# Narrower matmuls and vector updates in the block-inverse merge and in the q/k length sums, with one-time zeroing of two PSUM banks

A Trainium2 kernel in raw Bass, reviewed for correctness before it was run.

## The reference

~~~python
import numpy as np
import jax
import jax.numpy as jnp
def _softmax(x, axis=-1):
    return jax.nn.softmax(x, axis=axis)
def _gelu(x):
    return jax.nn.gelu(x, approximate=True)
def _silu(x):
    return jax.nn.silu(x)
def _sigmoid(x):
    return jax.nn.sigmoid(x)
def _layernorm(x, axis=-1, eps=1e-05):
    m = jnp.mean(x, axis=axis, keepdims=True)
    v = jnp.var(x, axis=axis, keepdims=True)
    return (x - m) / jnp.sqrt(v + eps)
def _scatter_add(tgt, idx, src, axis=0):
    return tgt.at[idx].add(src)
def _segment_sum(src, seg, n):
    return jax.ops.segment_sum(src, seg, n)
kernel_name = 'mk_seq_preln_d2_jaxref_r8_d94889'
def setup_inputs(seed: int=0):
    np.random.seed(seed)
    _w = jnp.asarray
    def _L0_attn_setup():
        import jax, jax.numpy as jnp
        import numpy as np
        B, T, D = (2, 512, 128)
        H, DK, DV, K = (16, 64, 128, 4)
        EPS = 1e-06
        def _causal_conv_silu(x, w):
            Kw = w.shape[1]
            xp = jnp.pad(x, ((0, 0), (Kw - 1, 0), (0, 0)))
            y = sum((w[:, j] * xp[:, j:j + x.shape[1], :] for j in range(Kw)))
            return jax.nn.silu(y)
        def _l2_norm(x, eps=EPS):
            n = jnp.sqrt(jnp.sum(x * x, axis=-1, keepdims=True))
            return x / jnp.maximum(n, eps)
        def _rms_norm(x, eps=EPS):
            x32 = x.astype(jnp.float32)
            ms = jnp.mean(x32 * x32, axis=-1, keepdims=True)
            return x32 * jax.lax.rsqrt(ms + eps)
        def _gdn_recurrence(q, k, v, alpha, beta):
            def step(S, inp):
                q_t, k_t, v_t, a_t, b_t = inp
                kS = jnp.einsum('bhd,bhdv->bhv', k_t, S)
                kkS = jnp.einsum('bhd,bhv->bhdv', k_t, kS)
                S = a_t[..., None, None] * (S - b_t[..., None, None] * kkS) + jnp.einsum('bhd,bhv->bhdv', k_t, v_t)
                o_t = jnp.einsum('bhdv,bhd->bhv', S, q_t)
                return (S, o_t)
            S0 = jnp.zeros((q.shape[0], H, DK, DV), dtype=jnp.float32)
            tm = lambda a: jnp.moveaxis(a, 1, 0)
            S, o = jax.lax.scan(step, S0, (tm(q), tm(k), tm(v), tm(alpha), tm(beta)))
            return (jnp.moveaxis(o, 0, 1), S)
        key = jax.random.key(seed)
        ks = jax.random.split(key, 13)
        s = lambda d: 1.0 / np.sqrt(d)
        inp = {'x': jax.random.normal(ks[0], (B, T, D), dtype=jnp.float32), 'Wq': jax.random.normal(ks[1], (H * DK, D), dtype=jnp.float32) * s(D), 'Wk': jax.random.normal(ks[2], (H * DK, D), dtype=jnp.float32) * s(D), 'Wv': jax.random.normal(ks[3], (H * DV, D), dtype=jnp.float32) * s(D), 'Wb': jax.random.normal(ks[4], (H, D), dtype=jnp.float32) * s(D), 'Wa': jax.random.normal(ks[5], (H, D), dtype=jnp.float32) * s(D), 'A_log': jax.random.normal(ks[6], (H,), dtype=jnp.float32) * 0.5, 'dt_bias': jax.random.normal(ks[7], (H,), dtype=jnp.float32) * 0.5, 'Wo': jax.random.normal(ks[8], (D, H * DV), dtype=jnp.float32) * s(H * DV), 'conv_q': jax.random.normal(ks[9], (H * DK, K), dtype=jnp.float32) * s(K), 'conv_k': jax.random.normal(ks[10], (H * DK, K), dtype=jnp.float32) * s(K), 'conv_v': jax.random.normal(ks[11], (H * DV, K), dtype=jnp.float32) * s(K)}
        return inp
    _L0_attn_in = _L0_attn_setup()
    def _L0_ffn_setup():
        import jax, jax.numpy as jnp
        import numpy as np
        key = jax.random.key(seed)
        kx, kw = jax.random.split(key)
        x = jax.random.normal(kx, (32, 512, 128), dtype=jnp.float32)
        weight = jax.random.normal(kw, (128, 128), dtype=jnp.float32) * 0.01
        return {'x': x, 'weight': weight}
    _L0_ffn_in = _L0_ffn_setup()
    def _L1_attn_setup():
        import jax, jax.numpy as jnp
        import numpy as np
        B, S, DIN, DIM = (1, 512, 128, 128)
        NH, NKV = (16, 4)
        HD = DIM // NH
        GS = NH // NKV
        key = jax.random.key(seed)
        ks = jax.random.split(key, 5)
        def w(k, shape, fan_in):
            return jax.random.normal(k, shape, jnp.float32) * fan_in ** (-0.5)
        return {'x': jax.random.normal(ks[0], (B, S, DIN), jnp.float32), 'wq': w(ks[1], (DIM, DIN), DIN), 'wk': w(ks[2], (NKV * HD, DIN), DIN), 'wv': w(ks[3], (NKV * HD, DIN), DIN), 'wo': w(ks[4], (DIM, DIM), DIM)}
    _L1_attn_in = _L1_attn_setup()
    def _L1_ffn_setup():
        import jax, jax.numpy as jnp
        import numpy as np
        B, L, D, E, K, DFF = (2, 256, 128, 8, 2, 512)
        key = jax.random.key(seed)
        kx, kr, kg, ku, kd = jax.random.split(key, 5)
        scale = 0.02
        return {'x': jax.random.normal(kx, (B, L, D), dtype=jnp.float32), 'Wr': jax.random.normal(kr, (E, D), dtype=jnp.float32) * scale, 'Wg': jax.random.normal(kg, (E, DFF, D), dtype=jnp.float32) * scale, 'Wu': jax.random.normal(ku, (E, DFF, D), dtype=jnp.float32) * scale, 'Wd': jax.random.normal(kd, (E, D, DFF), dtype=jnp.float32) * scale}
    _L1_ffn_in = _L1_ffn_setup()
    _d = {'L0_attn_x': _L0_attn_in['x'], 'L0_attn_Wq': _L0_attn_in['Wq'], 'L0_attn_Wk': _L0_attn_in['Wk'], 'L0_attn_Wv': _L0_attn_in['Wv'], 'L0_attn_Wb': _L0_attn_in['Wb'], 'L0_attn_Wa': _L0_attn_in['Wa'], 'L0_attn_A_log': _L0_attn_in['A_log'], 'L0_attn_dt_bias': _L0_attn_in['dt_bias'], 'L0_attn_Wo': _L0_attn_in['Wo'], 'L0_attn_conv_q': _L0_attn_in['conv_q'], 'L0_attn_conv_k': _L0_attn_in['conv_k'], 'L0_attn_conv_v': _L0_attn_in['conv_v'], 'L0_ffn_weight': _L0_ffn_in['weight'], 'L1_attn_wq': _L1_attn_in['wq'], 'L1_attn_wk': _L1_attn_in['wk'], 'L1_attn_wv': _L1_attn_in['wv'], 'L1_attn_wo': _L1_attn_in['wo'], 'L1_ffn_Wr': _L1_ffn_in['Wr'], 'L1_ffn_Wg': _L1_ffn_in['Wg'], 'L1_ffn_Wu': _L1_ffn_in['Wu'], 'L1_ffn_Wd': _L1_ffn_in['Wd']}
    _x0 = _d['L0_attn_x']
    _d['L0_attn_x'] = jax.random.normal(jax.random.fold_in(jax.random.key(seed), 1), (8, 256, 128), dtype=_x0.dtype)
    del _x0
    return _d
def reference(L0_attn_x, L0_attn_Wq, L0_attn_Wk, L0_attn_Wv, L0_attn_Wb, L0_attn_Wa, L0_attn_A_log, L0_attn_dt_bias, L0_attn_Wo, L0_attn_conv_q, L0_attn_conv_k, L0_attn_conv_v, L0_ffn_weight, L1_attn_wq, L1_attn_wk, L1_attn_wv, L1_attn_wo, L1_ffn_Wr, L1_ffn_Wg, L1_ffn_Wu, L1_ffn_Wd):
    def _L0_attn_ref(x, Wq, Wk, Wv, Wb, Wa, A_log, dt_bias, Wo, conv_q, conv_k, conv_v):
        import jax, jax.numpy as jnp
        import numpy as np
        B, T, D = (2, 512, 128)
        H, DK, DV, K = (16, 64, 128, 4)
        EPS = 1e-06
        def _causal_conv_silu(x, w):
            Kw = w.shape[1]
            xp = jnp.pad(x, ((0, 0), (Kw - 1, 0), (0, 0)))
            y = sum((w[:, j] * xp[:, j:j + x.shape[1], :] for j in range(Kw)))
            return jax.nn.silu(y)
        def _l2_norm(x, eps=EPS):
            n = jnp.sqrt(jnp.sum(x * x, axis=-1, keepdims=True))
            return x / jnp.maximum(n, eps)
        def _rms_norm(x, eps=EPS):
            x32 = x.astype(jnp.float32)
            ms = jnp.mean(x32 * x32, axis=-1, keepdims=True)
            return x32 * jax.lax.rsqrt(ms + eps)
        def _gdn_recurrence(q, k, v, alpha, beta):
            def step(S, inp):
                q_t, k_t, v_t, a_t, b_t = inp
                kS = jnp.einsum('bhd,bhdv->bhv', k_t, S)
                kkS = jnp.einsum('bhd,bhv->bhdv', k_t, kS)
                S = a_t[..., None, None] * (S - b_t[..., None, None] * kkS) + jnp.einsum('bhd,bhv->bhdv', k_t, v_t)
                o_t = jnp.einsum('bhdv,bhd->bhv', S, q_t)
                return (S, o_t)
            S0 = jnp.zeros((q.shape[0], H, DK, DV), dtype=jnp.float32)
            tm = lambda a: jnp.moveaxis(a, 1, 0)
            S, o = jax.lax.scan(step, S0, (tm(q), tm(k), tm(v), tm(alpha), tm(beta)))
            return (jnp.moveaxis(o, 0, 1), S)
        Bx, Tx = (x.shape[0], x.shape[1])
        q = _causal_conv_silu(x @ Wq.T, conv_q).reshape(Bx, Tx, H, DK)
        k = _causal_conv_silu(x @ Wk.T, conv_k).reshape(Bx, Tx, H, DK)
        v = _causal_conv_silu(x @ Wv.T, conv_v).reshape(Bx, Tx, H, DV)
        q = _l2_norm(q)
        k = _l2_norm(k)
        a_lin = (x @ Wa.T).astype(jnp.float32)
        alpha = jnp.exp(-jnp.exp(A_log) * jax.nn.softplus(a_lin + dt_bias))
        beta = 2.0 * jax.nn.sigmoid(x @ Wb.T)
        o, _S = _gdn_recurrence(q.astype(jnp.float32), k.astype(jnp.float32), v.astype(jnp.float32), alpha, beta)
        o = _rms_norm(o).astype(x.dtype).reshape(Bx, Tx, H * DV)
        return o @ Wo.T
    def _L0_ffn_ref(x, weight):
        import jax, jax.numpy as jnp
        import numpy as np
        b_weight = jnp.sign(weight)
        return jnp.einsum('bsi,oi->bso', x, b_weight)
    def _L1_attn_ref(x, wq, wk, wv, wo):
        import jax, jax.numpy as jnp
        import numpy as np
        B, S, DIN, DIM = (1, 512, 128, 128)
        NH, NKV = (16, 4)
        HD = DIM // NH
        GS = NH // NKV
        b, s, _ = x.shape
        q = (x @ wq.T).reshape(b, s, NKV, GS, HD)
        k = (x @ wk.T).reshape(b, s, NKV, HD)
        v = (x @ wv.T).reshape(b, s, NKV, HD)
        scale = jnp.asarray(HD ** 0.5, x.dtype)
        att = jnp.einsum('bsgmd,btgd->bgmst', q, k) / scale
        causal = jnp.triu(jnp.ones((s, s), bool), 1)
        att = jnp.where(causal, -jnp.inf, att)
        att = jax.nn.softmax(att, axis=-1)
        ctx = jnp.einsum('bgmst,btgd->bsgmd', att, v).reshape(b, s, DIM)
        return ctx @ wo.T
    def _L1_ffn_ref(x, Wr, Wg, Wu, Wd):
        import jax, jax.numpy as jnp
        import numpy as np
        B, L, D, E, K, DFF = (2, 256, 128, 8, 2, 512)
        Bb, Ll, Dd = x.shape
        T = Bb * Ll
        xt = x.reshape(T, Dd)
        logits = jnp.einsum('td,ed->te', xt, Wr)
        scores = jax.nn.softmax(logits, axis=-1)
        k_scores, k_ids = jax.lax.top_k(scores, K)
        eps = jnp.finfo(x.dtype).eps
        k_w = k_scores / (k_scores.sum(axis=-1, keepdims=True) + eps)
        combine = jnp.sum(jax.nn.one_hot(k_ids, E, dtype=x.dtype) * k_w[..., None], axis=1)
        g = jnp.einsum('td,efd->etf', xt, Wg)
        u = jnp.einsum('td,efd->etf', xt, Wu)
        h = jax.nn.relu(g) * u
        out_e = jnp.einsum('etf,edf->etd', h, Wd)
        out = jnp.einsum('te,etd->td', combine, out_e)
        return out.reshape(Bb, Ll, Dd)
    x = L0_attn_x
    x = x + _L0_attn_ref(_layernorm(x, axis=-1), L0_attn_Wq, L0_attn_Wk, L0_attn_Wv, L0_attn_Wb, L0_attn_Wa, L0_attn_A_log, L0_attn_dt_bias, L0_attn_Wo, L0_attn_conv_q, L0_attn_conv_k, L0_attn_conv_v)
    x = x + _L0_ffn_ref(_layernorm(x, axis=-1), L0_ffn_weight)
    x = x + _L1_attn_ref(_layernorm(x, axis=-1), L1_attn_wq, L1_attn_wk, L1_attn_wv, L1_attn_wo)
    x = x + _L1_ffn_ref(_layernorm(x, axis=-1), L1_ffn_Wr, L1_ffn_Wg, L1_ffn_Wu, L1_ffn_Wd)
    return x
_drawn_inputs = setup_inputs
def setup_inputs(seed=0):
    import zlib
    import numpy as np
    out = dict(_drawn_inputs(seed))
    spreads = {}
    factors = {'L1_attn_wq': 3.449,
     'L1_attn_wk': 3.567,
     'L1_ffn_Wr': 8.0,
     'L1_ffn_Wg': 8.0,
     'L1_ffn_Wu': 8.0,
     'L1_ffn_Wd': 8.0}
    for name, (base, spread) in spreads.items():
        noise = np.random.default_rng([zlib.crc32(name.encode()), seed]).standard_normal(out[name].shape)
        drawn = base * np.exp(spread * noise) if base else spread * noise
        out[name] = jnp.asarray(drawn.astype(out[name].dtype))
    for name, factor in factors.items():
        out[name] = (out[name] * factor).astype(out[name].dtype)
    return out
~~~

## The kernel before

This version passed the check below.

Parts that the change does not touch are left out, as marked.

~~~python
import concourse.bass as bass
from concourse import mybir
from contextlib import ExitStack
import struct
F32 = mybir.dt.float32
BF16 = mybir.dt.bfloat16
ALU = mybir.AluOpType
ACT = mybir.ActivationFunctionType
AX = mybir.AxisListType
NB, T, D = 8, 256, 128
H, DK, DV = 16, 64, 128
NE, DFF = 8, 512
NP = NB // 2
NT = 16
GH = 2
NG = H // GH
NJ = GH * 4
NN = NP * NG
RK = 10
LAG = 9
def flat(a):
    names = "abcde"[:len(a.shape) - 1]
    return a.rearrange("p " + " ".join(names) + " -> p (" + " ".join(names) + ")")
def program(nc, x_d, wqkv_d, conv_d, wab_d, gate_d, wo_d, sgn_d, awq_d, awk_d, awv_d, awo_d,
            wr_d, wg_d, wu_d, wd_d, acst_d, ident_d, bmask_d, emask_d, lmask_d, sel_d, reset_d, tri_d, amask_d, out_d):
    with ExitStack() as ctx:
        def sb(name, shape, dt=F32):
            return ctx.enter_context(nc.sbuf_tensor(name, shape, dt))
        def sem(name):
            return ctx.enter_context(nc.semaphore(name))
        bank = [ctx.enter_context(nc.psum_tensor(f"bank{i}", [128, 512], F32)) for i in range(8)]
        X = sb("X", [128, NT, 128])
        ident = sb("ident", [128, 128])
        identb = sb("identb", [128, 128], BF16)
        emask = sb("emask", [128, 256])
        emaskb = sb("emaskb", [128, 2, 128], BF16)
        lmask = sb("lmask", [128, 2, 64])
        sel = sb("sel", [128, 78])
        wab = sb("wab", [128, 96])
        cst = sb("cst", [128, 1])
        nh = sb("nh", [128, 8])
        conv = sb("conv", [128, 32, 4])
        acst = sb("acst", [128, 5])
        WQ = sb("WQ", [128, 6144])
        wqkv = WQ[:, 0:4096]
        wo = WQ[:, 4096:6144].rearrange("p (h d) -> p h d", h=H)
        SM = sb("SM", [128, 6405])
        gB, gE = SM[32:48, 0:512], SM[32:48, 512:1024]
        gx, gl, gc, gn, reset = (SM[0:80, o:o + 512] for o in (3072, 3584, 4096, 4608, 5120))
        spl = SM[0:80, 5632:6400].bitcast(BF16).rearrange("p (k t) -> p k t", k=3)
        gate = SM[0:80, 6400:6405]
        CRt = SM[0:6, 0:1024].bitcast(BF16).rearrange("p (s h t) -> p s h t", s=2, h=GH)
        DRt = SM[0:6, 1024:3072].bitcast(BF16).rearrange("p (s h b k t) -> p s h b k t", s=2, h=GH, b=2, k=2)
        KQ = sb("KQ", [128, RK, 2, 2, 256])
        AMt = sb("AM", [128, 3, GH, 2, 768])
        YF = sb("YF", [128, NJ, 128])
        YP = sb("YP", [128, NJ, 64])
        XP = sb("XP", [128, NJ, 64])
        SU = sb("SU", [128, 1056])
# ... lines 60 to 63 left out
        bmask = sb("bmask", [128, 64])
        idle = sb("idle", [128, 512], BF16)
        ones = sb("ones", [128, 32])
        ST = sb("ST", [128, 8, 32])
        scratch = nc.dram_tensor("scratch", (4, 12, 32, 32), F32, kind="Internal").ap()
        PP = sb("PP", [128, NJ, 64])
        Vt = sb("V", [128, 4, GH, 4, 128])
        U = sb("U", [128, GH, 4, 128])
# ... lines 72 to 80 left out
        RR = sb("RR", [128, 2, 4, GH])
        KQf = flat(KQ[:, :, :, :, :])
        wg = KQf[:, 0:4096].rearrange("p (e f) -> p e f", e=NE)
        wu = KQf[:, 4096:8192].rearrange("p (e f) -> p e f", e=NE)
# ... lines 85 to 93 left out
        wd = WQ[:, 0:4096].rearrange("p (e f d) -> p e f d", e=NE, f=4)
        AMf = flat(AMt[:, :, :, :, :])
        HB = [AMf[:, 4096 + i * 512:4608 + i * 512] for i in range(8)]
        Vf, YFf, kyf, vyf = flat(Vt[:, :, :, :, :]), flat(YF[:, :, :]), flat(ky[:, :, :, :]), flat(vy[:, :, :, :])
        PT = [[AMf[:, i * 512:(i + 1) * 512] for i in range(8)], [Vf[:, i * 512:(i + 1) * 512] for i in range(8)]]
        MXP = [SM[:, o:o + 1024].bitcast(BF16).rearrange("p (c x m n) -> p c x m n", c=2, x=2, m=4) for o in (0, 1024)]
        QT = [SM[:, o:o + 1024].bitcast(BF16).rearrange("p (x m t) -> p x m t", x=2, m=4) for o in (2048, 3072)]
        KT = [SM[:, o:o + 256].bitcast(BF16).rearrange("p (x t) -> p x t", x=2) for o in (4096, 4352)]
        VZ = [SM[:, o:o + 256].rearrange("p (c g d) -> p c g d", c=2, g=4) for o in (4608, 4864)]
        kb = [SM[:, 5120:5632], SU[:, 0:512]]
        MXf = [SM[:, o:o + 32] for o in (5632, 5664)]
        MX = [m.rearrange("p (c x m g) -> p c x m g", c=2, x=2, m=4) for m in MXf]
        CT = [flat(U[:, :, :, :]).rearrange("p (c n) -> p c n", c=2), AMf[:, 8192:9216].rearrange("p (c n) -> p c n", c=2)]
        RC = [flat(YP[:, :, :]), YFf[:, 0:512]]
        ab = [[kc[:, i, :] for i in range(2)], [kyf[:, i * 512:i * 512 + 512] for i in range(2)]]
        yb = [[vc[:, i, :] for i in range(2)], [vyf[:, i * 512:i * 512 + 512] for i in range(2)]]
        RG = [et[:, 0, :], et[:, 1, :], qb[:, 0, :], qb[:, 1, :]]
        CMP = flat(XP[:, :, :])[:, 0:256].rearrange("p (t a b) -> p t a b", t=4, a=8)
        CM2 = flat(XP[:, :, :])[:, 256:512].rearrange("p (t a b) -> p t a b", t=4, a=8)
        LG = sb("LG", [128, 4, 8])
        SC = sb("SC", [128, 4, 8])
        S1 = sb("S1", [128, 4])
        CB = sb("CB", [128, 2, 4, 8])
        (l_x, l_id, l_wq, l_cv, l_wab, l_gate, l_sel, l_em, l_idp, l_lm, l_rs, l_wo, l_ac, l_sgn) = (
            sem(f"l_{n}") for n in ("x", "id", "wq", "cv", "wab", "gate", "sel", "em", "idp", "lm", "rs", "wo", "ac", "sgn"))
        l_aw, l_gu, l_wd = sem("l_aw"), [sem(f"l_gu{i}") for i in range(8)], sem("l_wd")
        s_rows = [sem("s_rows0"), sem("s_rows1")]
        s_out = sem("s_out")
        s_set, s_zero, s_gexp = sem("s_set"), sem("s_zero"), sem("s_gexp")
        s_nst, s_nag, s_nvar, s_nrs, s_nxn, s_ntr, s_nxT = (
            sem(f"s_n{n}") for n in ("st", "ag", "var", "rs", "xn", "tr", "xT"))
        s_kproj, s_kcopy, s_ktap, s_kconv, s_ktanh, s_kfin, s_ksq, s_ksel = (
            sem(f"s_k{n}") for n in ("proj", "copy", "tap", "conv", "tanh", "fin", "sq", "sel"))
        s_vproj, s_vcopy, s_vtap, s_vconv, s_vtanh, s_vfin, s_vtr, s_vV = (
# ... lines 128 to 144 left out
        def ct_of(t):
            return (1 - t % 2) * 8 + (t // 2) % 8
        def squares_of(t):
            return (et, vc)[t // 2 % 2][:, t % 2, :] if t < NK0 else kc[:, t % 2, :]
        def ky_of(t):
# ... lines 150 to 156 left out
        def wbank(n, hh):
            return bank[1 if hh and n < NN - 3 else 4]
        def wide(b):
            return b[:, :].rearrange("p (j n) -> p j n", j=NJ)
        def mask(lv, q):
            return lmask[q, lv:lv + 1, :].to_broadcast([q.stop - q.start, NJ, 64])
        def N4(n):
# ... lines 164 to 166 left out
        ALL = slice(0, 128)
        NORMS = [(a, p, 4 * p, 4, xT[:, p % 3, :]) for a, p in
# ... lines 169 to 174 left out
        NI = {(a, i): k for k, (a, i, _, _, _) in enumerate(NORMS)}
        GAP = {}
# ... lines 177 to 188 left out
        GROUPS = [(g, c) for g in range(4) for c in range(2)]
        BSTEPS = [(0, g, 0) for g in range(4)] + [(1, g, m0) for g in range(4) for m0 in (0, 2)]
        STEPS = [("norm", 0), ("kv", 0)] + [("q", r) for r in range(4)] + [("max", k) for k in range(12)]
        STEPS += [("turn", k) for k in range(4)] + [("exp", a) for a in range(6)] + [("sum", 0), ("exp", 6), ("pv", 0)]
        STEPS += [("exp", a) for a in range(7, 12)] + [("sum", 1), ("pv", 1), ("fin", 0)]
        DSTEPS = [(0, g, 0) for g in range(4)] + [(1, g, t) for g in range(4) for t in range(2)]
        SH, NA = 8, 40
        ITEMS = {}
# ... lines 197 to 199 left out
        NIT = max(ITEMS) + 1
        NORM_AT = {NA * q + 33: ("at", q + 1) for q in range(NP - 1)}
        NORM_EX = {NA * (p + 1) + 10: ("ex", p) for p in range(NP)}
        MORE = {NN + LAG: (0, 8), NN + LAG + 1: (8, 10), NN + LAG + 2: (18, 8)}
        DRAIN = 26
# ... lines 205 to 232 left out
        NS_SET = 9
        ONES = struct.unpack("f", struct.pack("I", 0x3F803F80))[0]
        NSU = 29
# ... lines 236 to 238 left out
        def _(e):
# ... lines 240 to 244 left out
            e.dma_start(gate[:, 0:3], gate_d).then_inc(l_gate, 16)
            e.dma_start(sel[:, :], sel_d).then_inc(l_sel, 16)
            e.dma_start(emask[:, :], emask_d).then_inc(l_em, 16)
            e.dma_start(bmask[:, :], bmask_d).then_inc(l_idp, 16)
# ... lines 249 to 253 left out
            e.wait_ge(s_zero, 4)
            def rows(n):
                p, g, sl = n // NG, n % NG, n % 2
                hs = [slice(32 * k + g * GH, 32 * k + g * GH + GH) for k in range(3)]
# ... lines 258 to 279 left out
            def weights():
                e.wait_ge(s_gk, 3 * (NN - 2))
                for dst, src in ((flat(awq), awq_d), (flat(awk), awk_d), (awv, awv_d), (wr, wr_d), (flat(tri), tri_d), (amask, amask_d),
                                 (flat(awo), awo_d)):
                    e.dma_start(dst, src).then_inc(l_aw, 16)
            def rows_first():
# ... lines 286 to 295 left out
            for n in range(NN):
                blocks(n)
                if n + 1 < NN: rows(n + 1)
                if n == NN - 3: weights()
            e.wait_ge(s_gk, 3 * NN)
# ... lines 301 to 311 left out
        def _(e):
# ... lines 313 to 323 left out
            def gap_wait(s):
                p = gap(s, "gates")
                if p is not None:
                    e.wait_ge(s_gd, 7 * p + 2)
                key = gap(s, "norm")
                if key is not None:
                    e.wait_ge(s_nxT, NI[key] + 1)
                p = gap(s, "signed")
                if p is not None:
                    e.wait_ge(s_sgx, p + 1)
            def kproj(t):
                p, g = t // 16, t // 2 - LAG - 1
                if t % 16 == 0:
                    e.wait_ge(s_nxT, NI["l0", p] + 1)
                if t >= NK0:
                    if t % 2:
                        e.wait_ge(s_vtap, 2 * g + 2)
                    else:
                        e.wait_ge(s_am, 6 * g + 5)
                elif t >= 2:
                    e.wait_ge(s_ktap, t - 1)
                ct = ct_of(t)
                e.matmul(kbank(t)[:, :], wqkv[:, ct * 128:(ct + 1) * 128], xT[:, p % 3, :],
                         start=True, stop=True).then_inc(s_kproj, 1)
            def ksel(t):
                i8, kq, p = (t // 2) % 8, t % 2, t // 16
                rows, o = (bank[7][64:80, :], 16) if kq else (bank[7][0:64, :], 64)
                if p and i8 == 0:
                    e.wait_ge(s_gn, p)
                e.wait_ge(s_ksq, t + 1)
                e.matmul(rows, sel[:, 14 - 2 * i8:14 - 2 * i8 + o], squares_of(t), start=i8 == 0, stop=i8 == 7).then_inc(s_ksel, 1)
            def gates(p):
                if p:
                    e.wait_ge(s_vV, 2 * (NG * p + 2 - LAG))
                b = bank[0 if p else 2]
                e.matmul(b[0:80, :], wab[:, 0:80], xT[:, p % 3, :], start=True, stop=True).then_inc(s_gab, 1)
                e.matmul(b[96:112, :], wab[:, 80:96], xT[:, p % 3, :], start=True, stop=True).then_inc(s_gab, 1)
            def vproj(v):
                n, hh = v // 2, v % 2
                ct = 16 + v % 16
                if hh:
                    e.wait_ge(s_exp, 6 * n + 6)
                else:
                    if n:
                        e.wait_ge(s_vV, v)
                    else:
                        e.wait_ge(s_ktap, NK0)
                    gap_wait(n + LAG)
                e.matmul(vbank(v)[:, :], wqkv[:, ct * 128:(ct + 1) * 128], xT[:, (n // NG) % 3, :],
# ... lines 373 to 383 left out
            def spans(i):
                return [(i, 0, 0, 512)] if i < 2 else [(0, 128, 0, 256), (1, 128, 256, 256)]
            def decay(n, i, hh):
                q, sl = 6 * n + 2 * i + hh, n % 2
                CR, DR = CRt[:, sl], DRt[:, sl]
# ... lines 389 to 395 left out
                for k, (b, s0, o, w) in enumerate(spans(i)):
                    e3 = bank[2][:, o:o + w].rearrange("p (k t) -> p k t", k=2)
                    e.matmul(e3, CR[0:6, hh, b * 256 + s0:b * 256 + s0 + 128], DR[0:6, hh, b, :, s0:256],
                             start=k == 0, stop=False, skip_group_check=True)
                    ins = e.matmul(e3[:, :, 0:128], identb[:, :], emaskb[:, :, :], start=False, stop=True,
                                   skip_group_check=True)
                ins.then_inc(s_ge, 1)
            def gram(n, i):
                m = n % RK
                if i == 0:
                    e.wait_ge(s_kfin, 2 * n + 2)
                    e.wait_ge(s_ktap, min(2 * (n + LAG) + 2, 2 * NN))
                    if n >= 4:
                        e.wait_ge(s_x, 8 * (n - 3))
                if n or i:
                    e.wait_ge(s_am, 6 * n + 2 * i)
                for b, s0, o, w in spans(i):
                    for hh in range(GH):
                        hp = 64 * hh
                        k3 = bank[(3, 1)[hh]][:, o:o + w].rearrange("p (k t) -> p k t", k=2)
                        ins = e.matmul(k3, KQ[hp:hp + 64, m, b, 0, s0:s0 + 128], KQ[hp:hp + 64, m, b, :, s0:256],
                                       start=True, stop=True)
                ins.then_inc(s_gk, 1)
            def block_of(n, j, q, a):
                return N4(n)[64 * q:64 * q + 64, j // 2, j % 2, a:a + 64]
            def fill(k):
                for _ in range(k):
                    e.matmul(bank[7][96:128, :], identb[:, 0:32], idle[:, :], start=True, stop=True)
            def inv_a(n, lv):
                if lv == 0 and n >= 2:
                    e.wait_ge(s_x, 8 * (n - 2) + (4 if n < NN - 1 else 8))
                elif lv == 0 and n:
                    e.wait_ge(s_in, n)
                elif lv:
                    e.wait_ge(s_ip, 2 * n + 1)
                e.wait_ge(s_ix, 2 * n + lv + 1)
                for j in range(NJ):
                    for q in range(2):
                        pq = slice(64 * q, 64 * q + 64)
                        ins = e.matmul(bank[4][pq, j * 64:j * 64 + 64], block_of(n, j, q, 64 * q), XP[pq, j, :],
                                       start=True, stop=True)
                ins.then_inc(s_ia, 1)
            def inv_b(n, lv):
                if n and lv == 0:
                    e.wait_ge(s_yfo, n)
                e.wait_ge(s_ip, 2 * n + lv + 1)
                for j in range(NJ):
                    for q in range(2):
                        pq = slice(64 * q, 64 * q + 64)
                        ins = e.matmul(bank[5][pq, j * 64:j * 64 + 64], PP[pq, j, :], YP[pq, j, :], start=True, stop=True)
                if lv == 1:
                    for j in range(NJ):
                        ins = e.matmul(bank[4][0:64, j * 64:j * 64 + 64], YP[0:64, j, :], PP[0:64, j, :],
                                       start=True, stop=True)
                ins.then_inc(s_ib, 1)
            def inv_c(n):
                e.wait_ge(s_id, n + 1)
                for j in range(NJ):
                    ins = e.matmul(bank[4][64:128, j * 64:j * 64 + 64], block_of(n, j, 0, 64), XP[0:64, j, :],
                                   start=True, stop=True)
                ins.then_inc(s_ic, 1)
            def inv_d(n):
                e.wait_ge(s_in, n + 1)
                for j in range(NJ):
                    ins = e.matmul(bank[5][0:64, j * 64:j * 64 + 64], PP[64:128, j, :], YP[64:128, j, :],
                                   start=True, stop=True)
                ins.then_inc(s_yfd, 1)
            def solve1(n):
                V = Vt[:, n % 4]
                if n:
                    e.wait_ge(s_r1, n)
# ... lines 467 to 473 left out
            def solve2(n):
                AM = AMt[:, n % 3]
# ... lines 476 to 480 left out
            def solve3(n):
                V = Vt[:, n % 4]
# ... lines 483 to 487 left out
            def out(n, hh):
                AM = AMt[:, n % 3]
# ... lines 490 to 500 left out
            def squares(n):
                e.wait_ge(s_ot, 2 * n + 2)
                qv = flat(qb[:, :, :]).rearrange("p (x a i) -> p x a i", a=4, i=32)
                for a in range(4):
                    ins = e.matmul(bank[6][32 * a:32 * a + 32, 0:256].rearrange("p (x i) -> p x i", i=32), ones[:, :], qv[:, :, a, :],
# ... lines 506 to 529 left out
                                   start=True, stop=True)
                ins.then_inc(s_sgp, 1)
            e.wait_ge(l_id, 16)
            norm(("l0", 0), bank[0], l_x, 16)
            e.wait_ge(l_wq, 16)
            for t in range(NK0):
                kproj(t)
                if t == 1:
                    e.wait_ge(l_wab, 16)
                    gates(0)
                    e.wait_ge(l_sel, 16)
                if t >= 4 and t % 2 == 0:
                    ksel(t - 4)
                    ksel(t - 3)
                if t == 13:
                    norm(("l0", 1), bank[5], s_nxn, 2)
                if t == 2:
                    e.wait_ge(s_set, NS_SET - 1)
                if t >= 2:
                    fill(2)
            for t in range(NK0 - 4, NK0):
                ksel(t)
            e.wait_ge(l_wo, 16)
            e.wait_ge(s_zero, 4)
            def att(ch, it):
                q, kind, k = step(it, ch)
                j = 2 * q + ch
                x = xT[:, 2, 256 * ch:256 * ch + 256]
                b, b5 = bankP(q, ch), bank5(j)
                if kind == "kv":
                    if q:
                        e.wait_ge(s_dc[ch], 2 * q)
                    elif ch:
                        e.wait_ge(s_gn, NP)
                    else:
                        e.wait_ge(s_exp, 6 * NN)
                        e.wait_ge(s_vtap, 2 * NN)
# ... lines 567 to 585 left out
                elif kind == "max":
# ... lines 587 to 598 left out
                    diagonal = b[:, :].rearrange("p (m t) -> p m t", m=per)[:, :, n - 128:n]
                    e.matmul(diagonal, identb[:, :], amaskT.unsqueeze(1).to_broadcast([128, per, 128]),
                             start=False, stop=True, skip_group_check=True).then_inc(s_bm[ch], 1)
                elif kind == "turn":
# ... lines 603 to 607 left out
                    for m in range(2):
                        for c in range(2):
                            ins = e.matmul(b[:, m * 256 + c * 128:m * 256 + c * 128 + 128], MXP[ch][:, c, y, 2 * m2 + m, :],
                                           identb[:, :], start=True, stop=True)
                    ins.then_inc(s_ct[ch], 1)
                elif kind == "exp":
# ... lines 614 to 624 left out
                    if t == c:
                        ins = e.matmul(b3, identb[:, :], emaskb[:, 1:2, :].to_broadcast([128, 4, 128]),
                                       start=False, stop=True, skip_group_check=True)
                    ins.then_inc(s_de[ch], 1)
# ... lines 629 to 771 left out
        def _(e):
            def norm(key):
# ... lines 774 to 776 left out
                b = bank[0] if i != 1 and i <= NI["at", 0] else bank[5]
                return e.activation(home[:, 0:w * 128], b[:, 0:w * 128], ACT.Copy).then_inc(s_nxT, 1)
            def kcopy(t):
                e.wait_ge(s_kproj, t + 1)
# ... lines 781 to 785 left out
                if t >= NK0:
                    e.wait_ge(s_ksel, t - 1)
                e.activation(kc_of(t), kbank(t)[:, :], ACT.Copy, scale=conv[:, ct_of(t), 3:4]).then_inc(s_ktap, 1)
            def ktanh(t):
                e.wait_ge(s_kconv, 3 * t + 3)
                e.activation(ky_of(t)[:, :, 3:259], kc_of(t).rearrange("p (b t) -> p b t", b=2), ACT.Tanh).then_inc(s_ktanh, 1)
            def ksq(t):
                e.wait_ge(s_kfin, t + 1)
                if 4 <= t < NK0:
                    e.wait_ge(s_ksel, t - 3)
                e.activation(squares_of(t).rearrange("p (b t) -> p b t", b=2), KQ[:, (t // 2) % RK, :, t % 2, :], ACT.Square).then_inc(s_ksq, 1)
            def vcopy(v):
                e.wait_ge(s_vproj, v + 1)
# ... lines 799 to 805 left out
                else:
                    e.wait_ge(s_ksel, NK0)
                e.activation(vc[:, v % 2, :], vbank(v)[:, :], ACT.Copy, scale=conv[:, 16 + v % 16, 3:4]).then_inc(s_vtap, 1)
            def vtanh(v):
# ... lines 810 to 844 left out
            def exp(n, i):
# ... lines 846 to 849 left out
                else:
                    e.wait_ge(s_ksel, NK0)
                e.activation(et[:, q % 2, :], bank[2][:, :], ACT.Exp).then_inc(s_exp, 1)
            def inv_yf(n):
                e.wait_ge(s_iy, 2 * n + 2)
                if n:
                    e.wait_ge(s_u2p, n)
                e.activation(YF[0:64, :, 0:64], YP[0:64], ACT.Copy).then_inc(s_yfc, 1)
                e.activation(YF[64:128, :, 64:128], YP[64:128], ACT.Copy).then_inc(s_yfc, 1)
            def inv_n(n):
                e.wait_ge(s_ic, n + 1)
                e.activation(PP[64:128], wide(bank[4])[64:128], ACT.Copy, scale=-1.0).then_inc(s_in, 1)
            def inv_o(n):
                e.wait_ge(s_yfd, n + 1)
                if n:
                    e.wait_ge(s_u2p, n)
                e.activation(YF[0:64, :, 64:128], wide(bank[5])[0:64], ACT.Copy).then_inc(s_yfo, 1)
            def u1(n):
                e.wait_ge(s_u1p, n + 1)
# ... lines 869 to 1014 left out
        def _(e):
            def norm(key):
# ... lines 1017 to 1031 left out
                e.wait_ge(s_nag, i + 1)
                e.tensor_scalar(rs[:, 0:w, 0], mv[:, 0:w, 1], 1e-5, None, ALU.add).then_inc(s_nvar, 1)
            def norm2(key):
                i = NI[key]
# ... lines 1036 to 1046 left out
            def v2(v):
                return vc[:, v % 2, :].rearrange("p (b t) -> p b t", b=2)
            def tap(c, y, ct, s_c, v, k):
                if k:
# ... lines 1051 to 1072 left out
            def gates1(p):
                e.wait_ge(s_gab, 2 * p + 2)
                b = bank[0 if p else 2]
                e.tensor_scalar(gx, b[0:80, :], gate[:, 1:2], None, ALU.add).then_inc(s_gd, 1)
                e.tensor_copy(gB, b[96:112, :]).then_inc(s_gd, 1)
            def gates2(p):
# ... lines 1079 to 1081 left out
                e.wait_ge(s_gd, d + 3)
                e.tensor_scalar(gl, gl, gate[:, 4:5], None, ALU.mult).then_inc(s_gd, 1)
                e.scalar_tensor_tensor(gE, gB, 0.0, gE, ALU.min, ALU.subtract).then_inc(s_gd, 1)
                e.wait_ge(s_gd, d + 4)
                e.tensor_tensor_scan(gc, reset, gl, 0.0, ALU.mult, ALU.add).then_inc(s_gd, 1)
                e.wait_ge(s_gd, d + 6)
                e.scalar_tensor_tensor(gc[32:48, :], gE, 0.6931471805599453, gc[32:48, :], ALU.add, ALU.add).then_inc(s_gd, 1)
            def lengths1(p):
                e.wait_ge(s_ksel, 16 * p + 16)
                e.tensor_scalar(gn, bank[7][0:80, :], 1e-12, None, ALU.max).then_inc(s_gn, 1)
            def lengths2(p):
                e.wait_ge(s_gl, 3 * p + 1)
                e.wait_ge(s_gd, 7 * p + 7)
                e.scalar_tensor_tensor(gn, gn, -0.5, gc, ALU.mult, ALU.add).then_inc(s_gs, 1)
            def lengths3(p):
                e.wait_ge(s_gl, 3 * p + 2)
                e.tensor_tensor(gn, gn, spl[:, 0, :], ALU.subtract).then_inc(s_gs, 1)
            def lengths4(p):
                e.wait_ge(s_gl, 3 * p + 3)
                e.tensor_tensor(spl[:, 2, :], gn, spl[:, 1, :], ALU.subtract).then_inc(s_gs, 1)
            def am(n, i):
                q = 6 * n + i
                part, hh = i // 2, i % 2
                AM = AMt[:, n % 3]
# ... lines 1106 to 1115 left out
            def inv_0(n):
                if n:
                    e.wait_ge(s_yfd, n)
                    e.wait_ge(s_yfc, 2 * n)
                e.wait_ge(s_su, NSU * n + NSU)
                TT = flat(PP[:, :, :]).rearrange("p (t m) -> p t m", t=16)
                e.transpose(TT, sub.rearrange("p a r t -> p t a r")[:, 0:16, :, :]).then_inc(s_tt, 1)
                e.wait_ge(s_tt, n + 1)
                e.tensor_tensor(YP[:, :, :].rearrange("p j (x t) -> p j x t", x=4),
                                       TT[:, :, 0:8].rearrange("p t m -> p m t").unsqueeze(2).to_broadcast([128, NJ, 4, 16]),
                                       bmask[:, :].rearrange("p (x t) -> p x t", x=4).unsqueeze(1).to_broadcast([128, NJ, 4, 16]),
                                       ALU.mult).then_inc(s_i0, 1)
                e.wait_ge(s_i0, n + 1)
                e.transpose(XP[:, :, :], YP[:, :, :]).then_inc(s_ix, 1)
            def inv_p(n, lv):
                e.wait_ge(s_ia, 2 * n + lv + 1)
                e.tensor_tensor(PP[:, :, :], wide(bank[4]), mask(lv, ALL), ALU.mult).then_inc(s_ip, 1)
            def inv_y(n, lv):
                e.wait_ge(s_ib, 2 * n + lv + 1)
                e.tensor_tensor(YP[:, :, :], YP[:, :, :], wide(bank[5]), ALU.subtract).then_inc(s_iy, 1)
                if lv == 0:
                    e.wait_ge(s_iy, 2 * n + 1)
                    e.transpose(XP[:, :, :], YP[:, :, :]).then_inc(s_ix, 1)
                else:
                    e.tensor_tensor(XP[0:64], XP[0:64], wide(bank[4])[0:64], ALU.subtract).then_inc(s_id, 1)
            def solve2(n):
                V = Vt[:, n % 4]
                e.wait_ge(s_v2p, n + 1)
                e.tensor_tensor(V[:, :, 1:4:2, :], V[:, :, 1:4:2, :], bank[6][:, :].rearrange("p (h b n) -> p h b n", h=GH, b=2),
                                ALU.subtract).then_inc(s_v2, 1)
            def rms(n):
                e.wait_ge(s_ms, n + 1)
                e.transpose(ST[:, :, :], bank[6][:, 0:256].rearrange("p (x i) -> p x i", i=32)).then_inc(s_mt, 1)
                e.wait_ge(s_mt, n + 1)
                if n:
                    e.wait_ge(s_r2, n)
                e.tensor_scalar(RR[:, 0, :, :], ST[:, :, 0].rearrange("p (h t) -> p t h", h=GH), 1.0 / 128, 1e-6,
                                ALU.mult, ALU.add).then_inc(s_r1, 1)
            def wout(n, hh):
                p, f = n // NG, 2 * n + hh
                e.wait_ge(s_wo, f + 1)
                if hh == 0:
                    e.wait_ge(s_r2, n + 1)
# ... lines 1159 to 1174 left out
            e.wait_ge(l_id, 16)
            e.tensor_copy(identb[:, :], ident[:, :]).then_inc(s_set, 1)
            norm2(("l0", 0))
            e.memset(idle[:, :], 0.0).then_inc(s_set, 1)
            e.memset(ones[:, :], 1.0).then_inc(s_set, 1)
            e.wait_ge(l_cv, 16)
            e.tensor_scalar(conv[:, :, :], conv[:, :, :], 0.5, None, ALU.mult).then_inc(s_set, 1)
            e.wait_ge(s_set, NS_SET - 1)
            for t in range(NK0):
# ... lines 1184 to 1195 left out
                if t == 3:
                    e.wait_ge(s_gexp, 1)
                    e.tensor_scalar(gate[:, 4:5], gate[:, 3:4], gate[:, 2:3], None, ALU.mult).then_inc(s_set, 1)
                    gates1(0)
                if t == 6:
# ... lines 1201 to 1230 left out
            def top(q, ch):
                to = lambda r: MXP[ch].rearrange("p c x m (g n) -> p (c x m) g n", g=2)[:, :, :, 48 + r]
                mx3 = MXf[ch].rearrange("p (y g) -> p y g", g=2)
                e.wait_ge(s_bx[ch], 12 * q + 12)
                e.tensor_scalar(MXf[ch], MXf[ch], -1.0, None, ALU.mult).then_inc(s_tp[ch], 1)
                e.wait_ge(s_tp[ch], 2 * q + 1)
                e.tensor_copy(to(0), mx3).then_inc(s_cm[ch], 1)
                e.wait_ge(s_cm[ch], 3 * q + 1)
                e.tensor_tensor(mx3, mx3, to(0), ALU.subtract).then_inc(s_tp[ch], 1)
                e.wait_ge(s_tp[ch], 2 * q + 2)
                e.tensor_copy(to(1), mx3).then_inc(s_cm[ch], 1)
                e.wait_ge(s_cm[ch], 3 * q + 2)
                e.tensor_tensor(to(2), mx3, to(1), ALU.subtract).then_inc(s_cm[ch], 1)
            def att(ch, it):
                q, kind, k = step(it, ch)
# ... lines 1246 to 1288 left out
            def router(p):
# ... lines 1290 to 1296 left out
                e.wait_ge(s_rd, a + 2)
                e.tensor_tensor(LG[:, :, :], LG[:, :, :], S1[:, :].unsqueeze(2).to_broadcast([128, 4, 8]), ALU.subtract).then_inc(s_rd, 1)
            def router2(p):
                a, r = 11 * p, 10 * p
                C = CB[:, p % 2]
# ... lines 1302 to 1325 left out
                e.wait_ge(s_cb, 4 * p + 1)
                e.tensor_scalar(S1[:, :], S1[:, :], 1.1920928955078125e-07, None, ALU.add).then_inc(s_cb, 1)
                e.wait_ge(s_cb, 4 * p + 2)
                e.reciprocal(S1[:, :], S1[:, :]).then_inc(s_cb, 1)
# ... lines 1330 to 1435 left out
        def _(e):
# ... lines 1437 to 1452 left out
            def substitute(n):
# ... lines 1454 to 1458 left out
                for k in range(14, 0, -1):
# ... lines 1460 to 1465 left out
                    e.tensor_tensor(sub[:, :, 0:k, k + 1:16], sub[:, :, 0:k, k + 1:16], tmp[:, :, 0:k, 0:15 - k],
                                    ALU.subtract).then_inc(s_su, 1)
            norm(("l0", 1))
            for s in range(LAG, NN + LAG + 3):
# ... lines 1470 to 1479 left out
                if g < NN: substitute(g)
                if gap(s + 1, "norm") is not None:
                    norm(gap(s + 1, "norm"))
            e.wait_ge(s_r2, NN)
            for key in [k[:2] for k in NORMS[NI["sg", NP - 1]:]]:
                norm(key)
def kernel(**inputs):
    import numpy as np
    import concourse.bacc as _bacc
    from concourse import mybir as _mybir
    from concourse.bass_utils import run_bass_kernel_spmd as _run
    i = {k: np.asarray(v) for k, v in inputs.items()}
    c = np.ascontiguousarray
    f4 = np.float32
    r = np.arange(128)
    arrays = {
        "x": i["L0_attn_x"],
        "wqkv": np.concatenate([i["L0_attn_Wq"].T, i["L0_attn_Wk"].T, i["L0_attn_Wv"].T], axis=1),
        "conv": np.concatenate([i["L0_attn_conv_q"], i["L0_attn_conv_k"], i["L0_attn_conv_v"]]).reshape(32, 128, 4).transpose(1, 0, 2),
        "wo": i["L0_attn_Wo"].T.reshape(16, 128, 128).transpose(1, 0, 2),
        "sgn": i["L0_ffn_weight"].T,
        "awq": i["L1_attn_wq"].T.reshape(128, 2, 2, 4, 8).transpose(0, 1, 3, 2, 4).reshape(128, 128),
        "awk": i["L1_attn_wk"].T,
        "awv": i["L1_attn_wv"].T,
        "wr": i["L1_ffn_Wr"].T,
        "wg": i["L1_ffn_Wg"].transpose(2, 0, 1),
        "wu": i["L1_ffn_Wu"].transpose(2, 0, 1),
        "wd": i["L1_ffn_Wd"].transpose(2, 0, 1).reshape(4, 128, 8, 128).transpose(1, 2, 0, 3),
    }
    s, t = r[:, None], r[None, :]
    lm = np.zeros((128, 6, 64), f4)
    for lv in range(6):
        m = 1 << lv
        a, b = (s % 64) // m, t[:, :64] // m
        lm[:, lv, :] = (a % 2 == 1) & (b == a - 1)
    lm[:, 0, :] = (s % 2 == 0) & (t[:, :64] == s % 64 + 1)
    col = np.arange(78)[None, :] - 14 - s // 64
    sel = ((col == 0) | (col == 32)).astype(f4)
    wab = np.zeros((128, 96), f4)
    gate = np.zeros((80, 3), f4)
    for o, sign in ((0, 1), (32, -1), (64, -1)):
        wab[:, o:o + 16] = i["L0_attn_Wa"].T
        gate[o:o + 16] = np.stack([i["L0_attn_A_log"], i["L0_attn_dt_bias"], np.full(16, sign, f4)], axis=1)
    wab[:, 80:96] = i["L0_attn_Wb"].T
    reset = np.ones((80, 512), f4)
    reset[:, ::256] = 0
    e = np.arange(8)
    tri = np.stack([e[None, :] < e[:, None], e[None, :] > e[:, None]]).astype(f4)
    part = np.array([[0, 0, 1, 0, 2, 1], [0, 1, 0, 2, 0, 1]])
    acst = np.zeros((128, 5), f4)
    for k in range(96):
        row = 64 * (k // 48) + k % 48
        for side in range(2):
            j = part[side, k % 48 // 8]
            acst[row, 2 * side:2 * side + 2] = [-1.0 * (j >= 1), -1.0 * (j >= 2)]
    acst[[48, 49, 50, 112, 113, 114], 4] = 1
    arrays |= {
        "acst": acst,
        "ident": np.eye(128, dtype=f4),
        "bmask": -(s % 64 // 16 == t[:, :64] // 16).astype(f4),
        "emask": np.concatenate([np.where(t <= s, f4(-1e30), f4(0)), np.where(t < s, f4(-1e30), f4(0))], axis=1),
        "lmask": lm,
        "sel": sel,
        "wab": wab,
        "gate": gate,
        "reset": reset,
        "tri": np.broadcast_to(tri, (128, 2, 8, 8)).reshape(128, 128),
    }
    for k in ("awq", "awk"):
        w = np.zeros((128, arrays[k].shape[1] // 8, 64), f4)
        w[:, :, :48] = np.tile(arrays[k].reshape(128, -1, 8), (1, 1, 6))
        arrays[k] = w.reshape(128, -1)
    w = np.zeros((4, 32, 4, 128), f4)
    w[:, :8] = i["L1_attn_wo"].T.reshape(4, 4, 8, 128).transpose(0, 2, 1, 3)
    arrays["awo"] = w.reshape(128, 512)
    bits = (np.where(s < t, f4(-1e30), f4(0)).view(np.uint32) >> 16).astype(np.uint16)
    arrays["amask"] = c(bits).view(np.float32)
    order = ("x", "wqkv", "conv", "wab", "gate", "wo", "sgn", "awq", "awk", "awv", "awo", "wr", "wg", "wu", "wd", "acst", "ident",
             "bmask", "emask", "lmask", "sel", "reset", "tri", "amask")
    arrays = {k: arrays[k] for k in order}
    nc = _bacc.Bacc("TRN2", target_bir_lowering=False, num_devices=1)
    arrays = {f"in_{k}_dram": c(v) for k, v in arrays.items()}
    args = [nc.dram_tensor(k, v.shape, _mybir.dt.from_np(v.dtype), kind="ExternalInput").ap() for k, v in arrays.items()]
    out = nc.dram_tensor("out_0_dram", (NB, T, D), _mybir.dt.float32, kind="ExternalOutput").ap()
    program(nc, *args, out)
    res = _run(nc, [arrays], core_ids=[0])
    return res.results[0]["out_0_dram"]
~~~

## The change

The change drops work whose result is known to be zero or is masked to zero. In the two merge levels of the 64×64 triangular inverse, only the even column blocks of the first product are kept by its mask, and only the odd column blocks of the second can be non-zero, so the matmuls and the in-place subtractions now cover only those columns. The selector matmul for the squared lengths of k becomes two 16-row matmuls at partitions 0 and 32, which lets the selector shrink from 78 to 30 columns. Banks 4 and 7 are cleared once in the prologue so that later full-width reads find finite values where nothing is written any more.

~~~diff
--- before.py
+++ after.py
@@ -34,9 +34,9 @@
         identb = sb("identb", [128, 128], BF16)
         emask = sb("emask", [128, 256])
         emaskb = sb("emaskb", [128, 2, 128], BF16)
         lmask = sb("lmask", [128, 2, 64])
-        sel = sb("sel", [128, 78])
+        sel = sb("sel", [128, 30])
         wab = sb("wab", [128, 96])
         cst = sb("cst", [128, 1])
         nh = sb("nh", [128, 8])
         conv = sb("conv", [128, 32, 4])
@@ -346,13 +346,14 @@
                 e.matmul(kbank(t)[:, :], wqkv[:, ct * 128:(ct + 1) * 128], xT[:, p % 3, :],
                          start=True, stop=True).then_inc(s_kproj, 1)
             def ksel(t):
                 i8, kq, p = (t // 2) % 8, t % 2, t // 16
-                rows, o = (bank[7][64:80, :], 16) if kq else (bank[7][0:64, :], 64)
                 if p and i8 == 0:
                     e.wait_ge(s_gn, p)
                 e.wait_ge(s_ksq, t + 1)
-                e.matmul(rows, sel[:, 14 - 2 * i8:14 - 2 * i8 + o], squares_of(t), start=i8 == 0, stop=i8 == 7).then_inc(s_ksel, 1)
+                for o in ((64,) if kq else (0, 32)):
+                    ins = e.matmul(bank[7][o:o + 16, :], sel[:, 14 - 2 * i8:30 - 2 * i8], squares_of(t), start=i8 == 0, stop=i8 == 7)
+                ins.then_inc(s_ksel, 1)
             def gates(p):
                 if p:
                     e.wait_ge(s_vV, 2 * (NG * p + 2 - LAG))
                 b = bank[0 if p else 2]
@@ -420,8 +421,11 @@
                 return N4(n)[64 * q:64 * q + 64, j // 2, j % 2, a:a + 64]
             def fill(k):
                 for _ in range(k):
                     e.matmul(bank[7][96:128, :], identb[:, 0:32], idle[:, :], start=True, stop=True)
+            def half(a, lv, odd):
+                m = 16 << lv
+                return a.rearrange("p (x y t) -> p x y t", y=2, t=m)[:, :, odd, :]
             def inv_a(n, lv):
                 if lv == 0 and n >= 2:
                     e.wait_ge(s_x, 8 * (n - 2) + (4 if n < NN - 1 else 8))
                 elif lv == 0 and n:
@@ -431,22 +435,23 @@
                 e.wait_ge(s_ix, 2 * n + lv + 1)
                 for j in range(NJ):
                     for q in range(2):
                         pq = slice(64 * q, 64 * q + 64)
-                        ins = e.matmul(bank[4][pq, j * 64:j * 64 + 64], block_of(n, j, q, 64 * q), XP[pq, j, :],
-                                       start=True, stop=True)
+                        ins = e.matmul(half(bank[4][pq, j * 64:j * 64 + 64], lv, 0), block_of(n, j, q, 64 * q),
+                                       half(XP[pq, j, :], lv, 0), start=True, stop=True)
                 ins.then_inc(s_ia, 1)
             def inv_b(n, lv):
                 if n and lv == 0:
                     e.wait_ge(s_yfo, n)
                 e.wait_ge(s_ip, 2 * n + lv + 1)
                 for j in range(NJ):
                     for q in range(2):
                         pq = slice(64 * q, 64 * q + 64)
-                        ins = e.matmul(bank[5][pq, j * 64:j * 64 + 64], PP[pq, j, :], YP[pq, j, :], start=True, stop=True)
+                        ins = e.matmul(half(bank[5][pq, j * 64:j * 64 + 64], lv, 1), PP[pq, j, :], half(YP[pq, j, :], lv, 1),
+                                       start=True, stop=True)
                 if lv == 1:
                     for j in range(NJ):
-                        ins = e.matmul(bank[4][0:64, j * 64:j * 64 + 64], YP[0:64, j, :], PP[0:64, j, :],
+                        ins = e.matmul(bank[4][0:64, j * 64:j * 64 + 32], YP[0:64, j, :], PP[0:64, j, 0:32],
                                        start=True, stop=True)
                 ins.then_inc(s_ib, 1)
             def inv_c(n):
                 e.wait_ge(s_id, n + 1)
@@ -544,8 +549,11 @@
                 if t == 13:
                     norm(("l0", 1), bank[5], s_nxn, 2)
                 if t == 2:
                     e.wait_ge(s_set, NS_SET - 1)
+                    for o in (0, 32, 64):
+                        e.matmul(bank[7][o:o + 32, :], identb[:, 0:32], idle[:, :], start=True, stop=True)
+                    e.matmul(bank[4][:, :], identb[:, :], idle[:, :], start=True, stop=True)
                 if t >= 2:
                     fill(2)
             for t in range(NK0 - 4, NK0):
                 ksel(t)
@@ -1131,14 +1139,17 @@
                 e.wait_ge(s_ia, 2 * n + lv + 1)
                 e.tensor_tensor(PP[:, :, :], wide(bank[4]), mask(lv, ALL), ALU.mult).then_inc(s_ip, 1)
             def inv_y(n, lv):
                 e.wait_ge(s_ib, 2 * n + lv + 1)
-                e.tensor_tensor(YP[:, :, :], YP[:, :, :], wide(bank[5]), ALU.subtract).then_inc(s_iy, 1)
+                odd = lambda a: a.rearrange("p (j y t) -> p j y t", y=2, t=16 << lv)[:, :, 1, :]
+                y = odd(flat(YP[:, :, :]))
+                e.tensor_tensor(y, y, odd(bank[5][:, :]), ALU.subtract).then_inc(s_iy, 1)
                 if lv == 0:
                     e.wait_ge(s_iy, 2 * n + 1)
                     e.transpose(XP[:, :, :], YP[:, :, :]).then_inc(s_ix, 1)
                 else:
-                    e.tensor_tensor(XP[0:64], XP[0:64], wide(bank[4])[0:64], ALU.subtract).then_inc(s_id, 1)
+                    e.tensor_tensor(XP[0:64, :, 0:32], XP[0:64, :, 0:32], wide(bank[4])[0:64, :, 0:32],
+                                    ALU.subtract).then_inc(s_id, 1)
             def solve2(n):
                 V = Vt[:, n % 4]
                 e.wait_ge(s_v2p, n + 1)
                 e.tensor_tensor(V[:, :, 1:4:2, :], V[:, :, 1:4:2, :], bank[6][:, :].rearrange("p (h b n) -> p h b n", h=GH, b=2),
@@ -1512,10 +1523,9 @@
         m = 1 << lv
         a, b = (s % 64) // m, t[:, :64] // m
         lm[:, lv, :] = (a % 2 == 1) & (b == a - 1)
     lm[:, 0, :] = (s % 2 == 0) & (t[:, :64] == s % 64 + 1)
-    col = np.arange(78)[None, :] - 14 - s // 64
-    sel = ((col == 0) | (col == 32)).astype(f4)
+    sel = (np.arange(30)[None, :] - 14 == s // 64).astype(f4)
     wab = np.zeros((128, 96), f4)
     gate = np.zeros((80, 3), f4)
     for o, sign in ((0, 1), (32, -1), (64, -1)):
         wab[:, o:o + 16] = i["L0_attn_Wa"].T
~~~

## The check

The check is the build for the chip, then a run in the instruction-level simulator with its race detector on. The run must end, and the outputs must be finite and agree with the reference within bounds. The ways it can end:

A. it passes
B. a data race: two accesses to the same memory (SBUF, PSUM or DRAM) that nothing orders, a PSUM bank conflict among them
C. a semaphore race: a wait that different increments can meet, or an increment or clear that is not ordered with a wait and can change what the wait sees
D. deadlock or hang: instructions wait on each other for ever, whether the build finds the cycle, the simulator stops, or the run times out
E. NaN or inf turns up in an output or on the way
F. wrong values: finite, but they differ from the reference by more than the check allows
G. a read of memory that was never written or still holds another tile's data, or an access out of bounds
H. the build refuses the kernel: no space, an operand or instruction that the hardware rules do not allow, or a check of the builder such as low-precision accumulation
I. the chip stops the program with an error

## The review, before the run

**Bank 7, length sums.** `lengths1` still reads `bank[7][0:80, :]`, but `ksel` now writes only rows 0–15, 32–47 and 64–79.
- Rows 16–31 and 48–63 come from the new matmuls `for o in (0, 32, 64)` at t == 2. They run on the PE after `e.wait_ge(s_set, NS_SET - 1)`, the same guard the neighbouring `fill` relies on for `identb` and `idle`. The first `ksel` is issued at t == 4.
- The zeros stay, because nothing shown writes those rows during the recurrence. The old selector also summed zeros there.
- The three accumulation groups lie in quadrants 0, 1 and 2, and `fill` lies in quadrant 3. No `start` clears another open group's written-bits.
- The PSUM page of the Trainium skill says that clearing the bits leaves the data alone. `start` on rows 0–15 therefore does not disturb rows 16–31.

**Selector.** The window `14 - 2*i8 : 30 - 2*i8` runs from 14:30 down to 0:16, inside 30 columns. Output row r is one where r = 2·i8 + s//64, as before. Start partition 32 with 16 rows is a legal column tile; `gates` already uses `b[96:112]`.

**s_ksel.** There is still one increment per call, on the last matmul. Waits of `16 * p + 16`, `t - 1` and `t - 3` keep their meaning. PE completion order covers the first matmul of the pair.

**Bank 4, first product.** The mask is non-zero only where the row block is odd and the column block is the even one before it.
- `half(..., lv, 0)` gives columns 0–15 and 32–47 at level 0, and 0–31 at level 1. These are all the columns the mask keeps.
- `inv_p` still reads `wide(bank[4])` in full, so unwritten columns must be finite, since NaN times 0 is NaN. For n = 0 at level 0 they hold the prologue zeros, which cover all 128×512. Later they hold earlier matmul results, which are finite.
- Those older writes are PE writes that precede `inv_a` in program order, so `s_ia` orders them for the reader. The waits for reuse (`s_x`, `s_in`, `s_ip`) are unchanged.

**Bank 5, second product.** PP has non-zero rows only in odd blocks, and YP is block-diagonal at size 16<<lv before the level. PPᵀ·Y is therefore non-zero only in odd column blocks.
- `inv_b` writes exactly these, and `inv_y` reads exactly these. `odd` splits 512 columns into 16 pairs of 16 or 8 pairs of 32, and the pairs never straddle a 64-wide j block.
- `inv_d` and `inv_o` still write and read full width.

**X update at level 1.** YᵀPP has only columns 0–31, because PP does. `PP[0:64, j, 0:32]`, the 32-column output and the subtraction on `XP[0:64, :, 0:32]` agree. `s_id` still gates `inv_c`, which then overwrites rows 64–127 in full.

**Shapes.** At level 1 the split has x = 1, and both output and moving operand are [64, 1, 32]. At level 0 both are [64, 2, 16]. The vector operand is [128, 16, 16] or [128, 8, 32] on all three sides, with one PSUM input.

**Least trust: the bank 4 clear at t == 2.** It has no wait for a reader of bank 4, and `kbank` is not shown. If an early projection lived in bank 4, the clear would race with its evacuation. The visible waits argue against that:
- Late even projections wait on `s_am`, which frees bank 3 of the gram pair. Late odd ones wait on `s_vtap`, consistent with the bank `vproj` takes after `s_exp`, which is bank 2.
- `vproj(0)` waits `s_ktap` for NK0, `gates(0)` is moved to bank 2 and the second norm to bank 5. All three point to early projections holding bank 0.
- `inv_a(0)` has no direct wait for an earlier user of bank 4.

**Deadlock.** No wait was added and no increment removed.

Chances: A 90%, B 3%, C 0.5%, D 0.5%, E 2%, F 2%, G 1%, H 1%, I 0%.
Forecast: A.

## The result

The version passed the check. It also gave the right result on a Trainium2 chip.

## An earlier try

An earlier version of this change read memory that it had not written, or went out of bounds:

~~~text
RuntimeError: Attempt to read data for psum tensor bank4 (id: 5) accessed memory that's partially uninitialized
~~~

From that version to this one:

~~~diff
--- before.py
+++ after.py
@@ -546,18 +546,19 @@
                 if t >= 4 and t % 2 == 0:
                     ksel(t - 4)
                     ksel(t - 3)
                 if t == 13:
                     norm(("l0", 1), bank[5], s_nxn, 2)
                 if t == 2:
                     e.wait_ge(s_set, NS_SET - 1)
                     for o in (0, 32, 64):
                         e.matmul(bank[7][o:o + 32, :], identb[:, 0:32], idle[:, :], start=True, stop=True)
+                    e.matmul(bank[4][:, :], identb[:, :], idle[:, :], start=True, stop=True)
                 if t >= 2:
                     fill(2)
             for t in range(NK0 - 4, NK0):
                 ksel(t)
             e.wait_ge(l_wo, 16)
             e.wait_ge(s_zero, 4)
             def att(ch, it):
                 q, kind, k = step(it, ch)
                 j = 2 * q + ch
~~~

## Which parts matter

Each of these was run through the same check:

- the change without its part at lines 350 to 354 (from `rows, o = (bank[7][64:80, :], 16) if kq else (bank[7][0:64, :], 64)`) of the kernel before: was refused by the build ("IndexError: slice (Some(14), Some(78), None) for dimension 1 is out of range [0, 30] for [128, 30] /   line 1573, in kernel: program(nc, *args, out) /   line 311, in program: @block.tensor")
- the change without its part at lines 548 to 1135 (from `if t >= 2:`) of the kernel before: read memory that it had not written, or went out of bounds ("RuntimeError: Attempt to read data for psum tensor bank7 (id: 8) accessed memory that's partially uninitialized")

## Why

The change narrows writes, so each full-width read that stays needs finite data in the columns and rows no longer written.

**Bank 7.**
- `lengths1` still reads `bank[7][0:80, :]`. `ksel` now writes 16 rows at partitions 0, 32 and 64, which leaves rows 16–31 and 48–63 to nobody.
- The loop `for o in (0, 32, 64)` writes zeros there at t == 2. The first `ksel` comes at t == 4 on the same engine, so it writes to a bank already cleared. `s_ksel` then orders the vector read.
- The variant that left out lines 548 to 1135 stopped with "psum tensor bank7 (id: 8) accessed memory that's partially uninitialized". That variant dropped both clears together with part of `inv_y`, so it shows the bank 7 need first and says nothing separate about the rest.
- The zeros must also survive `start=i8 == 0` at every later pass. The PSUM page of the Trainium skill says the flag clears written-bits over bank and quadrant and leaves the data. The passing run agrees.

**Bank 4.**
- `inv_p` multiplies all of `wide(bank[4])` by the mask. At level 0, `half(..., lv, 0)` writes columns 0–15 and 32–47 of each 64, so on the first trip columns 16–31 and 48–63 have no other writer that the reader can count on.
- The earlier try had the bank 7 clear and lacked only `e.matmul(bank[4][:, :], identb[:, :], idle[:, :], start=True, stop=True)`. It stopped with "psum tensor bank4 (id: 5) accessed memory that's partially uninitialized". That one line separates it from the passing version.
- On later trips those columns hold older finite results, and the mask makes them zero. The mask keeps an odd row block against the even column block before it, and those columns are exactly the ones written.
- The clear itself waits for `s_set` but not for a reader of the bank. `kbank` is not shown, so the text alone does not close this. The race detector passed it.

**Bank 5.** PP has rows only in odd blocks and YP is block-diagonal, so the second product is non-zero only in odd column blocks. `inv_b` writes those and `inv_y` reads the same ones through `odd`. A slip that narrowed only `inv_b` would subtract stale even columns from YP and give wrong values (not run on its own).

**Level 1 update.** PP has only columns 0–31, so `PP[0:64, j, 0:32]`, the 32-column output and `XP[0:64, :, 0:32]` match. `inv_c` rewrites rows 64–127 at full width, and `inv_n` reads those.

**Selector.** The 30 columns fit windows from 14:30 down to 0:16. With the old `ksel` kept, the build refused the slice 14 to 78 of 30, so the shorter selector needs the narrowed `ksel`.

**Semaphores.** `ksel` makes one or two matmuls but still one increment, on the last. The other narrowed steps keep their increments, so no wait changes its meaning.

The evidence does not settle which banks `kbank` uses, what every left-out line writes to bank 4, or whether the kernel became faster.

## On a chip

The version also gave the right result on a Trainium2 chip. A version without the clears was not run there: the Trainium skill's page on PSUM says data persists across kernels in a process, so such a version would read what an earlier kernel left there, or zeros in a fresh process. A non-finite leftover in bank 4 would become NaN under the mask; in bank 7 the slices in `rows` skip rows 16–31 and 48–63, so the code shown does not say that a leftover there would reach the output.

## The review in hindsight

The forecast was right. The deciding step was listing the reads that stayed full width and asking what fills the rest: "`inv_p` still reads `wide(bank[4])` in full, so unwritten columns must be finite", with the matching paragraph for rows 16–31 and 48–63 of bank 7. The earlier try and the left-out run failed on reads of exactly these two banks.

One inference in the doubtful place is weak. The review says the clues "point to early projections holding bank 0". But `kproj` waits with `e.wait_ge(s_ktap, t - 1)`, so projection t needs only taps up to t − 2 to be done. Two projections can be outstanding, which asks for at least two banks. At the point of the bank 4 clear, after `kproj(2)`, projections 1 and 2 may both still be unread, so naming bank 0 alone does not exclude bank 4. The claim that late odd projections use bank 2 is a guess of the same kind. The passing race detector closed this, and the argument did not.

## What to carry to other kernels

When a matmul is narrowed to the part of its output that can be non-zero, list every reader that stays wider and find what writes the remaining rows and columns before its first read; a mask of zeros does not excuse reading bytes never written. Check each bank separately: here one clear was not enough and the second bank failed on its own. For a one-time clear, also check that later `start` matmuls leave the cleared bytes alone and that nothing is still in flight in that bank.
